# State-space layers, two spatial attentions and multi-scale fusion on a feature map

A Trainium2 kernel in Tile, and a series of changes to it. Each change is traced through the code, then its result is given.

The kernel keeps a padded feature map `xt` in SBUF and takes it through two state-space layers, two attention passes and a multi-scale fusion that writes `out`. The first block treats 32 items (image, layer, 512-pixel chunk) in 32 steps each: a core of `spread_dt`, `spread_dtu`, `decay`, `scan`, `times_b` and `y_pair` runs for item `i`, while `background(i)` places work for items `i - 2` to `i + 2` at numbered steps. Inside `tc.manual_schedule()` each engine keeps the order in which the code calls it, so step numbers and list order decide what stands ahead of what on a queue. Projections share two PSUM slots of tag `mm`; `bc`, `da` and `y` have their own, and SBUF tags such as `h`, `u`, `z` and `tmp` rotate through fixed counts. A tile gets its slot at its first write, and the slot is free once its last reader has finished.

## The inputs

The reference program's inputs, by name, type and shape:

~~~text
x: float32 [2, 128, 64, 64]
L0_conv_embed_w: float32 [128, 128]
L0_conv_embed_b: float32 [128]
L0_conv_outc_w: float32 [128, 128]
L0_conv_outc_b: float32 [128]
L0_conv_ln_g: float32 [2, 128]
L0_conv_ln_b: float32 [2, 128]
L0_conv_in_w: float32 [2, 512, 128]
L0_conv_conv_w: float32 [2, 256, 1, 4]
L0_conv_conv_b: float32 [2, 256]
L0_conv_xproj_w: float32 [2, 40, 256]
L0_conv_dtproj_w: float32 [2, 256, 8]
L0_conv_dtproj_b: float32 [2, 256]
L0_conv_A_log: float32 [2, 256, 16]
L0_conv_ssm_D: float32 [2, 256]
L0_conv_mout_w: float32 [2, 128, 256]
L0_conv_ffn_w1: float32 [2, 512, 128]
L0_conv_ffn_b1: float32 [2, 512]
L0_conv_ffn_w2: float32 [2, 128, 512]
L0_conv_ffn_b2: float32 [2, 128]
L1_conv_Wq: float32 [128, 128, 3, 3]
L1_conv_bq: float32 [128]
L1_conv_Wk: float32 [128, 128, 3, 3]
L1_conv_bk: float32 [128]
L1_conv_Wv: float32 [128, 128, 3, 3]
L1_conv_bv: float32 [128]
L1_conv_Wo: float32 [128, 128, 1, 1]
L1_conv_bo: float32 [128]
L2_conv_wq: float32 [128, 128]
L2_conv_bq: float32 [128]
L2_conv_wk: float32 [128, 128]
L2_conv_bk: float32 [128]
L2_conv_wv: float32 [128, 128]
L2_conv_bv: float32 [128]
L2_conv_gamma: float32 [1]
L3_conv_conv_w: float32 [4, 128, 128, 3, 3]
L3_conv_conv_b: float32 [4, 128]
L3_conv_attn_in_w: float32 [384, 128]
L3_conv_attn_in_b: float32 [384]
L3_conv_attn_out_w: float32 [128, 128]
L3_conv_attn_out_b: float32 [128]
L3_conv_ln_g: float32 [128]
L3_conv_ln_b: float32 [128]
L3_conv_fus_w: float32 [128, 512]
L3_conv_fus_b: float32 [128]
~~~

## The kernel

This version passes the check below.

~~~python
from contextlib import ExitStack
import concourse.bass as bass
from concourse import mybir
from concourse._compat import with_exitstack
F32 = mybir.dt.float32
AF = mybir.ActivationFunctionType
ALU = mybir.AluOpType
AX = mybir.AxisListType
PSUM = bass.MemoryType.PSUM
ACT = mybir.EngineType.Activation
B, C, H, W = 2, 128, 64, 64
N = H * W
P = 128
CH = 512
NCH = N // CH
RPC = CH // W
NL = 2
DS = 16
DI = 2 * C
NJ = DI // P
R = (C + 15) // 16
NX = R + 2 * DS
KC = 4
NH = 8
HD = C // NH
SCALES = (1, 2, 4, 8)
NS = len(SCALES)
LN_EPS = 1e-5
BCB = 2
EXP_LN_SET = "natural_log_exp_and_others"
K_ID, K_CM, K_HS, K_VS, K_ONE = 0, 128, 256, 512, 528
NK = 656
_VEC = [("embed_b", 1), ("outc_b", 1)]
for _l in range(NL):
    _VEC += [
        (f"ln_g{_l}", 1), (f"ln_b{_l}", 1), (f"conv_b{_l}", NJ), (f"dt_b{_l}", NJ), (f"ssm_D{_l}", NJ),
        (f"ffn_b1{_l}", 4), (f"ffn_b2{_l}", 1), (f"A_log{_l}", NJ * DS),
    ]
_VEC += [
    ("bq1", 1), ("bk1", 1), ("bv1", 1), ("bo1", 1), ("bq2", 1), ("bk2", 1), ("bv2", 1), ("gamma", 1),
    ("conv_b3", NS), ("attn_in_b", 3), ("attn_out_b", 1), ("ln_g3", 1), ("ln_b3", 1), ("fus_b", 1),
]
VEC, NV = {}, 0
for _n, _k in _VEC:
    VEC[_n] = NV
    NV += _k
WL_IN, WL_XP, WL_MO, WL_W1, WL_W2 = 0, 512, 592, 848, 1360
NWL = 1872
WS_O, WS_Q, WS_K, WS_V, WS_IN, WS_OUT, WS_FUS = 0, 128, 256, 384, 512, 896, 1024
NWS = 1536
@with_exitstack
def tile_conv_seq(ctx: ExitStack, tc, x, consts, vecs, wemb, wlay, wconv, wdt, wqkv, wsmall, wms, out):
    nc = tc.nc
    kp = ctx.enter_context(tc.tile_pool(name="const", bufs=1))
    kc = kp.tile([P, NK], F32, name="kc")
    vec = kp.tile([P, NV], F32, name="vec")
    we = kp.tile([P, 2, C], F32, name="we")
    ws = kp.tile([P, NWS], F32, name="ws")
    xt = kp.tile([P, B, H + 2, W + 2], F32, name="xt")
    nc.sync.dma_start(kc, consts)
    nc.sync.dma_start(vec, vecs)
    nc.sync.dma_start(we, wemb)
    def xv(b, c):
        return xt[:, b, 1 + c * RPC : 1 + (c + 1) * RPC, 1 : W + 1]
    def rows(ap):
        return ap.rearrange("p (h w) -> p h w", w=W)
    for b in range(B):
        nc.gpsimd.memset(xt[:, b, 0, :], 0.0)
        nc.gpsimd.memset(xt[:, b, H + 1, :], 0.0)
        nc.gpsimd.memset(xt[:, b, 1 : H + 1, 0:1], 0.0)
        nc.gpsimd.memset(xt[:, b, 1 : H + 1, W + 1 : W + 2], 0.0)
    for c in range(NCH):
        nc.sync.dma_start(xv(0, c), x[0, :, c * RPC : (c + 1) * RPC, :])
    ident = kc[:, K_ID : K_ID + P]
    cm = kc[:, K_CM : K_CM + P]
    ones = kc[:, K_ONE : K_ONE + P]
    def v1(name, i=0):
        return vec[:, VEC[name] + i : VEC[name] + i + 1]
    def pick(row, k, m=P):
        return ident[:k, row : row + 1].to_broadcast([k, m])
    def layer_norm(n, src, centred, dst, g, beta, sp, mm, mmtag, stat, stattag):
        var = stat.tile([8, CH], F32, name="var", tag=stattag)
        for i in range(n):
            pc = mm.tile([P, CH], F32, name="pc", tag=mmtag)
            nc.tensor.matmul(pc, lhsT=cm, rhs=src(i), start=True, stop=True)
            nc.vector.tensor_copy(centred(i), pc)
            sq = sp.tile([P, CH], F32, name="sq", tag="sq", bufs=2)
            nc.scalar.activation(sq, pc, AF.Square)
            at = K_VS + 8 - i
            nc.tensor.matmul(var[:n], lhsT=kc[:, at : at + n], rhs=sq, start=(i == 0), stop=(i == n - 1))
        ve = sp.tile([8, CH], F32, name="ve", tag="ve", bufs=1)
        nc.vector.tensor_scalar(ve[:n], var[:n], LN_EPS, None, ALU.add)
        rs = sp.tile([8, CH], F32, name="rs", tag="rs", bufs=1)
        nc.scalar.activation(rs[:n], ve[:n], AF.Ln)
        nc.scalar.activation(rs[:n], rs[:n], AF.Exp, scale=-0.5)
        nt = sp.tile([8, CH], F32, name="nt", tag="sq", bufs=2)
        nc.vector.tensor_tensor(nt[:n], rs[:n], rs[:n], ALU.mult)
        nc.vector.tensor_tensor(nt[:n], nt[:n], ve[:n], ALU.mult)
        nc.vector.tensor_scalar(nt[:n], nt[:n], -0.5, 1.5, ALU.mult, ALU.add)
        nc.vector.tensor_tensor(rs[:n], rs[:n], nt[:n], ALU.mult)
        for i in range(n):
            pr = mm.tile([P, CH], F32, name="pr", tag=mmtag)
            nc.tensor.matmul(pr, lhsT=pick(i, n), rhs=rs[:n], start=True, stop=True)
            nc.vector.scalar_tensor_tensor(dst(i), centred(i), g, pr, ALU.mult, ALU.mult)
            nc.vector.tensor_scalar(dst(i), dst(i), beta, None, ALU.add)
    with ExitStack() as s, tc.manual_schedule():
        wp = s.enter_context(tc.tile_pool(name="l0w", bufs=1))
        sp = s.enter_context(tc.tile_pool(name="l0s", bufs=1))
        mm = s.enter_context(tc.tile_pool(name="l0mm", bufs=2, space=PSUM))
        bc = s.enter_context(tc.tile_pool(name="l0bc", bufs=3, space=PSUM))
        dap = s.enter_context(tc.tile_pool(name="l0da", bufs=2, space=PSUM))
        yp = s.enter_context(tc.tile_pool(name="l0y", bufs=1, space=PSUM))
        sel = wp.tile([P, 32], F32, name="sel")
        nc.vector.tensor_reduce(sel, ident.rearrange("p (q m) -> p m q", q=4), AX.X, ALU.add)
        fsel = wp.tile([P, 4, 4, 32], F32, name="fsel")
        for g in range(4):
            nc.vector.tensor_copy(fsel[:, g], ident[:, 32 * g : 32 * g + 32].unsqueeze(1).to_broadcast([P, 4, 32]))
        bsel = wp.tile([NX, 2 * DS, 32], F32, name="bsel")
        nc.vector.tensor_copy(bsel, ident[:NX, R:NX].unsqueeze(2).to_broadcast([NX, 2 * DS, 32]))
        def four(g):
            return fsel[:, g].rearrange("p q d -> p (q d)")
        def rep(at):
            return bsel[:, at : at + 4].rearrange("p q d -> p (q d)")
        nc.scalar.preload_act_table_set(EXP_LN_SET)
        wl, wu, wd, am = [], [], [], []
        for l in range(NL):
            w = wp.tile([P, NWL], F32, name=f"wl{l}")
            nc.sync.dma_start(w, wlay[l])
            cw = sp.tile([P, KC, DI], F32, name="cw", tag="h", bufs=5)
            nc.sync.dma_start(cw.rearrange("p k d -> p (k d)"), wconv[l : l + 1, :].to_broadcast([P, KC * DI]))
            d = wp.tile([R, DI], F32, name=f"wd{l}")
            nc.sync.dma_start(d, wdt[l])
            u = wp.tile([P, KC, DI], F32, name=f"wu{l}")
            for k in range(KC):
                nc.vector.tensor_tensor(u[:, k, :], w[:, WL_IN : WL_IN + DI], cw[:, k, :], ALU.mult)
            an = wp.tile([P, NJ * DS], F32, name=f"an{l}")
            nc.scalar.activation(an, vec[:, VEC[f"A_log{l}"] : VEC[f"A_log{l}"] + NJ * DS], AF.Exp)
            nc.vector.tensor_scalar(an, an, -1.0, None, ALU.mult)
            a = wp.tile([P, NJ, 4, 4], F32, name=f"am{l}")
            for g in range(4):
                pa = mm.tile([P, NJ, DS], F32, name="pa", tag="mm")
                nc.tensor.matmul(pa.rearrange("p j n -> p (j n)"), lhsT=four(g), rhs=an, start=True, stop=True)
                for q in range(4):
                    at = slice(32 * q, 32 * q + 32)
                    nc.vector.tensor_copy(a[at, :, g, :], pa[at, :, q::4])
            wl.append(w), wu.append(u), wd.append(d), am.append(a)
        for c in range(NCH):
            nc.sync.dma_start(xv(1, c), x[1, :, c * RPC : (c + 1) * RPC, :])
        items = [(b, l, c) for b in range(B) for l in range(NL) for c in range(NCH)]
        NI, NST, NSL = len(items), 8, 32
        st = [{} for _ in items]
        carries = {}
        prev_xn = [None]
        def has(i):
            return 0 <= i < NI
        def vl(name, i, k=0):
            return v1(f"{name}{items[i][1]}", k)
        def tv(i):
            b, _, c = items[i]
            return xv(b, c)
        def mmt(name, p=P):
            return mm.tile([p, CH], F32, name=name, tag="mm")
        def embed(i):
            if items[i][1] == 0:
                st[i]["pe"] = mmt("pe")
                nc.tensor.matmul(st[i]["pe"], lhsT=we[:, 0, :], rhs=tv(i), start=True, stop=True)
        def embed_out(i):
            if items[i][1] == 0:
                nc.scalar.activation(tv(i), rows(st[i].pop("pe")), AF.Identity, bias=v1("embed_b"))
        def ln_centre(w, k, i):
            pc = w["pc", k] = mmt("pc")
            nc.tensor.matmul(pc, lhsT=cm, rhs=tv(i), start=True, stop=True)
        def ln_square(w, k, i):
            if "sq" not in w:
                w["sq"] = sp.tile([P, 2, CH], F32, name="sq", tag="tmp", bufs=2)
                w["cen"] = sp.tile([P, 2, CH], F32, name="cen", tag="cen")
            pc = w.pop(("pc", k))
            nc.scalar.activation(w["sq"][:, k, :], pc, AF.Square)
            nc.scalar.copy(w["cen"][:, k, :], pc)
        def ln_var(w, n):
            var = w["var"] = mmt("var", 2)
            for k in range(n):
                at = K_VS + 8 - k
                nc.tensor.matmul(var[:n], lhsT=kc[:, at : at + n], rhs=w["sq"][:, k, :], start=(k == 0), stop=(k == n - 1))
        def ln_eps(w, n):
            w["ve"] = sp.tile([2, CH], F32, name="ve", tag="ve")
            nc.vector.tensor_scalar(w["ve"][:n], w.pop("var")[:n], LN_EPS, None, ALU.add)
        def ln_rs(w, n):
            w["rs"] = sp.tile([2, CH], F32, name="rs", tag="rs")
            nc.scalar.activation(w["rs"][:n], w["ve"][:n], AF.Ln)
            nc.scalar.activation(w["rs"][:n], w["rs"][:n], AF.Exp, scale=-0.5)
        def ln_newton(w, n):
            rs, ve = w["rs"][:n], w["ve"][:n]
            nt = sp.tile([2, CH], F32, name="nt", tag="nt")
            nc.gpsimd.tensor_tensor(nt[:n], rs, rs, ALU.mult)
            nc.gpsimd.tensor_tensor(nt[:n], nt[:n], ve, ALU.mult)
            nc.gpsimd.tensor_scalar(nt[:n], nt[:n], -0.5, 1.5, ALU.mult, ALU.add)
            nc.gpsimd.tensor_tensor(rs, rs, nt[:n], ALU.mult)
        def ln_spread(w, k, n):
            w["pr", k] = mmt("pr")
            nc.tensor.matmul(w["pr", k], lhsT=pick(k, n), rhs=w["rs"][:n], start=True, stop=True)
        def ln_scale(w, k, i):
            cen = w["cen"][:, k, :]
            nc.vector.scalar_tensor_tensor(cen, cen, vl("ln_g", i), w.pop(("pr", k)), ALU.mult, ALU.mult)
        def ln_shift(w, k, i, second):
            if second:
                dst = st[i]["x2"] = sp.tile([P, CH], F32, name="x2", tag="x2")
            else:
                xn = st[i]["xn"] = sp.tile([P, KC - 1 + CH], F32, name="xn", tag="xn", bufs=2)
                if items[i][2] == 0:
                    nc.gpsimd.memset(xn[:, : KC - 1], 0.0)
                else:
                    nc.gpsimd.tensor_copy(xn[:, : KC - 1], prev_xn[0][:, CH : CH + KC - 1])
                prev_xn[0] = xn
                dst = xn[:, KC - 1 :]
            nc.scalar.activation(dst, w["cen"][:, k, :], AF.Identity, bias=vl("ln_b", i))
        def pu_taps(i, j, ks):
            w = st[i]
            if ks[0] == 0:
                if j == 0:
                    w["u"] = sp.tile([P, NJ, CH], F32, name="u", tag="u", bufs=3)
                w["pu"] = mmt("pu")
            for k in ks:
                nc.tensor.matmul(
                    w["pu"], lhsT=wu[items[i][1]][:, k, j * P : (j + 1) * P], rhs=w["xn"][:, k : k + CH],
                    start=(k == 0), stop=(k == KC - 1),
                )
        def pu_out(i, j):
            nc.scalar.activation(st[i]["u"][:, j, :], st[i].pop("pu"), AF.Identity, bias=vl("conv_b", i, j))
        def pz_mm(i, j):
            if j == 0:
                st[i]["z"] = sp.tile([P, NJ, CH], F32, name="z", tag="z", bufs=2)
            at = WL_IN + DI + j * P
            st[i]["pz"] = mmt("pz")
            nc.tensor.matmul(st[i]["pz"], lhsT=wl[items[i][1]][:, at : at + P], rhs=st[i]["xn"][:, KC - 1 :], start=True, stop=True)
        def pz_out(i, j):
            nc.scalar.copy(st[i]["z"][:, j, :], st[i].pop("pz"))
        def silu(i, n):
            for o in [st[k][key] for k, key in ((n, "u"), (i, "z")) if has(k)]:
                nc.scalar.activation(o, o, AF.Silu)
            nc.scalar.preload_act_table_set(EXP_LN_SET)
        def xproj(i):
            w = st[i]
            pd = w["pd"] = mmt("pd", NX)
            for j in range(NJ):
                at = WL_XP + j * NX
                nc.tensor.matmul(pd, lhsT=wl[items[i][1]][:, at : at + NX], rhs=w["u"][:, j, :], start=(j == 0), stop=(j == NJ - 1))
        def xproj_out(i):
            st[i]["dbl"] = sp.tile([NX, CH], F32, name="dbl", tag="dbl")
            nc.scalar.copy(st[i]["dbl"], st[i].pop("pd"))
        def dtproj(i, j):
            st[i]["pt", j] = mmt("pt")
            nc.tensor.matmul(st[i]["pt", j], lhsT=wd[items[i][1]][:, j * P : (j + 1) * P], rhs=st[i]["dbl"][:R], start=True, stop=True)
        def dt_abs(i, j):
            w = st[i]
            if j == 0:
                w["e"] = sp.tile([P, NJ, CH], F32, name="e", tag="tmp", bufs=2)
                w["dt"] = sp.tile([P, NJ, CH], F32, name="dt", tag="dt", bufs=2)
            pt = w.pop(("pt", j))
            nc.scalar.activation(w["e"][:, j, :], pt, AF.Abs, bias=vl("dt_b", i, j))
            nc.vector.tensor_scalar(w["dt"][:, j, :], pt, vl("dt_b", i, j), 0.0, ALU.add, ALU.max)
        def dt_exp(i):
            w = st[i]
            nc.scalar.activation(w["e"], w["e"], AF.Exp, scale=-1.0)
        def dt_one(i):
            w = st[i]
            w["w1"] = sp.tile([P, NJ, CH], F32, name="w1", tag="tmp", bufs=2)
            nc.scalar.activation(w["w1"], w["e"], AF.Identity, bias=one)
        def dt_rest(i):
            w = st[i]
            nc.vector.scalar_tensor_tensor(w["e"], w["w1"], 1.0, w["e"], ALU.subtract, ALU.subtract)
            nc.scalar.activation(w["w1"], w["w1"], AF.Ln)
        def dt_sum(i):
            w = st[i]
            nc.vector.tensor_tensor(w["dt"], w["dt"], w["e"], ALU.subtract)
        def dt_end(i):
            w = st[i]
            w["dtu"] = sp.tile([P, NJ, CH], F32, name="dtu", tag="dtu")
            nc.gpsimd.tensor_tensor(w["dt"], w["dt"], w["w1"], ALU.add)
            nc.gpsimd.tensor_tensor(w["dtu"], w["dt"], w["u"], ALU.mult)
        def bc_mm(i, q, m):
            w = st[i]
            if m == 0:
                w["bc", q] = sp.tile([P, 4, CH], F32, name=("bb", "cb")[q], tag=("bb", "cb")[q], bufs=BCB)
            w["pb"] = mmt("pb")
            nc.tensor.matmul(w["pb"], lhsT=rep(q * DS + 4 * m), rhs=w["dbl"], start=True, stop=True)
            nc.scalar.copy(w["bc", q][:, m, :], w.pop("pb"))
        def spread_dt(g):
            i, s_ = divmod(g, NST)
            pdt = st[i]["pdt", s_] = bc.tile([P, CH], F32, name="pdt", tag="bc")
            nc.tensor.matmul(pdt, lhsT=four(s_ % 4), rhs=st[i]["dt"][:, s_ // 4, :], start=True, stop=True)
        def spread_dtu(g):
            i, s_ = divmod(g, NST)
            pdu = st[i]["pdu", s_] = bc.tile([P, CH], F32, name="pdu", tag="bc")
            nc.tensor.matmul(pdu, lhsT=four(s_ % 4), rhs=st[i]["dtu"][:, s_ // 4, :], start=True, stop=True)
        def times_b(g):
            i, s_ = divmod(g, NST)
            h = st[i]["h", s_] = sp.tile([P, 4, CH], F32, name="h", tag="h", bufs=5)
            pdu = st[i].pop(("pdu", s_))
            nc.vector.tensor_tensor(h, st[i]["bc", 0], pdu.unsqueeze(1).to_broadcast([P, 4, CH]), ALU.mult)
        def decay(t):
            g, m = divmod(t, 4)
            i, s_ = divmod(g, NST)
            j, gg = divmod(s_, 4)
            da = st[i]["da", s_, m] = dap.tile([P, CH], F32, name="da", tag="da")
            nc.scalar.activation(da, st[i]["pdt", s_], AF.Exp, scale=am[items[i][1]][:, j, gg, m : m + 1])
        def scan(t):
            g, m = divmod(t, 4)
            i, s_ = divmod(g, NST)
            j, gg = divmod(s_, 4)
            b, l, c = items[i]
            if (b, l) not in carries:
                carries[b, l] = sp.tile([P, NJ, 4, 4], F32, name="carry", tag="carry", bufs=2)
                nc.gpsimd.memset(carries[b, l], 0.0)
            h, da = st[i]["h", s_], st[i].pop(("da", s_, m))
            nc.vector.tensor_tensor_scan(h[:, m, :], da, h[:, m, :], carries[b, l][:, j, gg, m : m + 1], ALU.mult, ALU.add)
            if m == 3:
                nc.gpsimd.tensor_copy(carries[b, l][:, j, gg, :].unsqueeze(2), h[:, :, CH - 1 : CH])
                nc.gpsimd.tensor_tensor(h, h, st[i]["bc", 1], ALU.mult)
        def y_pair(g):
            i, s_ = divmod(g, NST)
            j, gg = divmod(s_, 4)
            if gg == 0:
                st[i]["py", j] = yp.tile([P, CH], F32, name="py", tag="y")
            py = st[i]["py", j]
            for m in range(4):
                for k in range(2):
                    r = 32 * (gg + k)
                    nc.tensor.matmul(
                        py[r : r + 32, :], lhsT=sel, rhs=st[i]["h", s_ + k][:, m, :], start=(m == 0), stop=(m == 3),
                        tile_position=(0, r),
                    )
        def y_out(i, j):
            u = st[i]["u"][:, j, :]
            nc.vector.scalar_tensor_tensor(u, u, vl("ssm_D", i, j), st[i].pop(("py", j)), ALU.mult, ALU.add)
        def gate(i):
            nc.gpsimd.tensor_tensor(st[i]["z"], st[i]["z"], st[i]["u"], ALU.mult)
        def mix_out(i):
            po = st[i]["po"] = mmt("po")
            for j in range(NJ):
                at = WL_MO + j * P
                nc.tensor.matmul(po, lhsT=wl[items[i][1]][:, at : at + P], rhs=st[i]["z"][:, j, :], start=(j == 0), stop=(j == NJ - 1))
        def mix_add(i):
            nc.vector.tensor_tensor(tv(i), tv(i), rows(st[i].pop("po")), ALU.add)
        def ffn_up(i, f):
            w = st[i]
            if f == 0:
                w["hid"] = sp.tile([P, 4, CH], F32, name="hid", tag="h", bufs=5)
            ph = mmt("ph")
            at = WL_W1 + f * P
            nc.tensor.matmul(ph, lhsT=wl[items[i][1]][:, at : at + P], rhs=w["x2"], start=True, stop=True)
            nc.scalar.activation(w["hid"][:, f, :], ph, AF.Identity, bias=vl("ffn_b1", i, f))
        def gelu(i):
            nc.scalar.activation(st[i]["hid"], st[i]["hid"], AF.Gelu)
            nc.scalar.preload_act_table_set(EXP_LN_SET)
        def ffn_down(i, fs):
            if fs[0] == 0:
                st[i]["pf"] = mmt("pf")
            for f in fs:
                at = WL_W2 + f * P
                nc.tensor.matmul(st[i]["pf"], lhsT=wl[items[i][1]][:, at : at + P], rhs=st[i]["hid"][:, f, :], start=(f == 0), stop=(f == 3))
        def ffn_add(i):
            b, l, c = items[i]
            if l == NL - 1:
                xr = st[i]["xr"] = sp.tile([P, CH], F32, name="xr", tag="xr")
                nc.sync.dma_start(xr, x[b, :, c * RPC : (c + 1) * RPC, :].rearrange("c h w -> c (h w)"))
            nc.vector.scalar_tensor_tensor(tv(i), rows(st[i].pop("pf")), vl("ffn_b2", i), tv(i), ALU.add, ALU.add)
        def out_mm(i):
            if items[i][1] == NL - 1:
                st[i]["po"] = mmt("po2")
                nc.tensor.matmul(st[i]["po"], lhsT=we[:, 1, :], rhs=tv(i), start=True, stop=True)
        def out_add(i):
            if items[i][1] == NL - 1:
                nc.vector.scalar_tensor_tensor(tv(i), rows(st[i].pop("po")), v1("outc_b"), rows(st[i].pop("xr")), ALU.add, ALU.add)
            st[i].clear()
        def background(i):
            todo = [[] for _ in range(NSL)]
            def at(t, f, *a):
                todo[t].append((f, a))
            n, p, q, r = i + 1, i - 1, i - 2, i + 2
            if has(q):
                at(3, gelu, q)
                at(6, ffn_down, q, (0, 1)), at(7, ffn_down, q, (2, 3)), at(9, ffn_add, q)
                at(11, out_mm, q), at(12, out_add, q)
            if has(p):
                at(6, y_out, p, 1), at(6, gate, p)
                at(8, mix_out, p), at(10, mix_add, p)
            if has(n):
                at(0, pu_taps, n, 0, (0, 1)), at(1, pu_taps, n, 0, (2, 3)), at(2, pu_out, n, 0)
                at(3, pu_taps, n, 1, (0, 1)), at(4, pu_taps, n, 1, (2, 3)), at(5, pu_out, n, 1)
                at(14, xproj, n), at(15, xproj_out, n)
                at(16, dtproj, n, 0), at(17, dt_abs, n, 0), at(17, dtproj, n, 1), at(18, dt_abs, n, 1)
                at(19, dt_exp, n), at(20, dt_one, n), at(21, dt_rest, n), at(22, dt_sum, n), at(22, dt_end, n)
                for m in range(4):
                    at(22 + m, bc_mm, n, 0, m)
                    at(26 + m, bc_mm, n, 1, m)
            if has(i):
                at(1, pz_mm, i, 0), at(3, pz_out, i, 0)
                at(5, pz_mm, i, 1), at(6, pz_out, i, 1)
            if has(i) or has(n):
                at(11, silu, i, n)
            pair = [(k, second) for k, second in ((p, True), (r, False)) if has(k)]
            if has(r):
                at(10, embed, r), at(11, embed_out, r)
            w, m = {}, len(pair)
            for k, (it, second) in enumerate(pair):
                at(12 + k, ln_centre, w, k, it)
                at(13 + k, ln_square, w, k, it)
                at(27, ln_spread, w, k, m), at(28, ln_scale, w, k, it)
                at(29, ln_shift, w, k, it, second)
            if pair:
                at(15, ln_var, w, m), at(16, ln_eps, w, m), at(18, ln_rs, w, m), at(19, ln_newton, w, m)
            if has(p):
                for f in range(4):
                    at(30 + f // 2, ffn_up, p, f)
            if has(i):
                at(23, y_out, i, 0)
            return todo
        one = wp.tile([P, 1], F32, name="one")
        nc.gpsimd.memset(one, 1.0)
        NG, NT = NI * NST, NI * NSL
        for i in range(-2, NI + 2):
            todo = background(i)
            for t_ in range(NSL):
                t = i * NSL + t_
                g, m = divmod(t, 4)
                if m == 0 and 0 <= g + 1 < NG:
                    spread_dt(g + 1)
                if m == 2 and 0 <= g + 1 < NG:
                    spread_dtu(g + 1)
                if m == 0 and g % 2 == 1 and 0 <= g - 3 < NG:
                    y_pair(g - 3)
                if 0 <= t + 2 < NT:
                    decay(t + 2)
                if 0 <= t < NT:
                    scan(t)
                if m == 3 and 0 <= g + 1 < NG:
                    times_b(g + 1)
                for f, a in todo[t_]:
                    f(*a)
    wbig = ctx.enter_context(tc.tile_pool(name="wbig", bufs=1))
    wq = wbig.tile([P, 3, 9, C], F32, name="wq", tag="wbig")
    nc.sync.dma_start(wq, wqkv)
    nc.sync.dma_start(ws, wsmall)
    QG = 256
    with ExitStack() as s:
        sp = s.enter_context(tc.tile_pool(name="ats", bufs=1))
        pss = s.enter_context(tc.tile_pool(name="atps", bufs=2, space=PSUM))
        pst = s.enter_context(tc.tile_pool(name="atpt", bufs=2, space=PSUM))
        psa = s.enter_context(tc.tile_pool(name="atpa", bufs=1, space=PSUM))
        psm = s.enter_context(tc.tile_pool(name="atpm", bufs=1, space=PSUM))
        def attention(b, project, biases, scale, finish):
            q = sp.tile([P, N], F32, name="q", tag="q")
            k = sp.tile([P, N], F32, name="k", tag="k")
            vt = sp.tile([P, N // P, C], F32, name="vt", tag="vt")
            for which in (1, 2, 0):
                for c2 in range(NCH // 2):
                    pp = pss.tile([P, 2, CH], F32, name="pp", tag="s")
                    for i in range(2):
                        project(which, 2 * c2 + i, pp[:, i, :])
                    if which < 2:
                        dst = (q, k)[which][:, c2 * 2 * CH : (c2 + 1) * 2 * CH].rearrange("p (a f) -> p a f", a=2)
                        nc.scalar.activation(dst, pp, AF.Identity, bias=biases[which])
                        continue
                    vs = sp.tile([P, 2, CH], F32, name="vs", tag="vs", bufs=1)
                    nc.scalar.activation(vs, pp, AF.Identity, bias=biases[which])
                    for i in range(2):
                        pt = pst.tile([P, 4, P], F32, name="pvt", tag="t")
                        for a in range(4):
                            nc.tensor.transpose(pt[:, a, :], vs[:, i, a * P : (a + 1) * P], ident)
                        at = (2 * c2 + i) * 4
                        nc.vector.tensor_copy(vt[:, at : at + 4, :], pt)
            for grp in range(N // QG):
                pts = [sp.tile([P, 4, QG], F32, name="pt", tag="pt", bufs=10) for _ in range(NCH)]
                rec = sp.tile([P, 2], F32, name="rec", tag="rec", bufs=2)
                for it in range(QG // P):
                    qa = grp * QG + it * P
                    sc = sp.tile([P, N], F32, name="sc", tag="sc", bufs=3)
                    mx = sp.tile([P, NCH // 2], F32, name="mx", tag="mx", bufs=3)
                    for c2 in range(NCH // 2):
                        pq = pss.tile([P, 2, CH], F32, name="pq", tag="s")
                        for i in range(2):
                            at = (2 * c2 + i) * CH
                            nc.tensor.matmul(pq[:, i, :], lhsT=q[:, qa : qa + P], rhs=k[:, at : at + CH], start=True, stop=True)
                        dst = sc[:, c2 * 2 * CH : (c2 + 1) * 2 * CH].rearrange("p (a f) -> p a f", a=2)
                        nc.vector.tensor_scalar(dst, pq, 1.0, None, ALU.mult, ALU.max, accum_out=mx[:, c2 : c2 + 1])
                    nm = sp.tile([P, 1], F32, name="nm", tag="nm", bufs=3)
                    nc.vector.tensor_reduce(nm, mx, AX.X, ALU.max)
                    nc.vector.tensor_scalar(nm, nm, -scale, None, ALU.mult)
                    sm = sp.tile([P, 1], F32, name="sm", tag="sm", bufs=3)
                    nc.scalar.activation(sc, sc, AF.Exp, bias=nm, scale=scale, accum_out=sm)
                    nc.vector.reciprocal(rec[:, it : it + 1], sm)
                    for c in range(NCH):
                        pt = pst.tile([P, 4, P], F32, name="ptt", tag="t")
                        for a in range(4):
                            at = c * CH + a * P
                            nc.tensor.transpose(pt[:, a, :], sc[:, at : at + P], ident)
                        nc.vector.tensor_copy(pts[c][:, :, it * P : (it + 1) * P], pt)
                po = psa.tile([P, QG], F32, name="po", tag="acc")
                for jt in range(N // P):
                    nc.tensor.matmul(po, lhsT=vt[:, jt, :], rhs=pts[jt // 4][:, jt % 4, :], start=(jt == 0), stop=(jt == N // P - 1))
                pr = psm.tile([P, QG], F32, name="pr", tag="m")
                for it in range(QG // P):
                    dg = sp.tile([P, P], F32, name="dg", tag="dg", bufs=2)
                    nc.vector.tensor_scalar(dg, ident, rec[:, it : it + 1], None, ALU.mult)
                    nc.tensor.matmul(pr[:, it * P : (it + 1) * P], lhsT=ones, rhs=dg, start=True, stop=True)
                rb = sp.tile([P, QG], F32, name="rb", tag="rb", bufs=2)
                nc.scalar.copy(rb, pr)
                on = sp.tile([P, QG], F32, name="on", tag="on", bufs=2)
                nc.vector.tensor_tensor(on, po, rb, ALU.mult)
                finish(grp, on)
        def xg(b, grp):
            r = QG // W
            return xt[:, b, 1 + grp * r : 1 + (grp + 1) * r, 1 : W + 1]
        for b in range(B):
            def project(which, c, ps, b=b):
                for tap in range(9):
                    dy, dx = divmod(tap, 3)
                    rhs = xt[:, b, c * RPC + dy : (c + 1) * RPC + dy, dx : dx + W]
                    nc.tensor.matmul(ps, lhsT=wq[:, which, tap, :], rhs=rhs, start=(tap == 0), stop=(tap == 8))
            def finish(grp, on, b=b):
                p2 = psm.tile([P, QG], F32, name="p2", tag="m")
                nc.tensor.matmul(p2, lhsT=ws[:, WS_O : WS_O + C], rhs=on, start=True, stop=True)
                nc.vector.scalar_tensor_tensor(xg(b, grp), rows(p2), v1("bo1"), xg(b, grp), ALU.add, ALU.add)
            attention(b, project, [v1("bq1"), v1("bk1"), v1("bv1")], float(C) ** -0.5, finish)
        wm = wbig.tile([P, NS, 9, C], F32, name="wm", tag="wbig")
        nc.sync.dma_start(wm, wms)
        for b in range(B):
            def project(which, c, ps, b=b):
                at = WS_Q + which * C
                nc.tensor.matmul(ps, lhsT=ws[:, at : at + C], rhs=xv(b, c), start=True, stop=True)
            def finish(grp, on, b=b):
                nc.vector.scalar_tensor_tensor(xg(b, grp), rows(on), v1("gamma"), xg(b, grp), ALU.mult, ALU.add)
            attention(b, project, [v1("bq2"), v1("bk2"), v1("bv2")], 1.0, finish)
    with ExitStack() as s:
        sp = s.enter_context(tc.tile_pool(name="mss", bufs=1))
        mm = s.enter_context(tc.tile_pool(name="msmm", bufs=3, space=PSUM))
        st = s.enter_context(tc.tile_pool(name="msst", bufs=1, space=PSUM))
        pbp = s.enter_context(tc.tile_pool(name="mspb", bufs=2, space=PSUM))
        pac = s.enter_context(tc.tile_pool(name="mspa", bufs=2, space=PSUM))
        spread = sp.tile([P, NS, NS, P], F32, name="spread")
        for si in range(NS):
            for ti in range(NS):
                r = si * 32 + ti
                src = ident[:, r : r + 4 * (NH - 1) + 1 : 4].unsqueeze(2).to_broadcast([P, NH, HD])
                nc.vector.tensor_copy(spread[:, si, ti, :].rearrange("p (h d) -> p h d", h=NH), src)
        for b in range(B):
            up, dif = {}, {}
            prev, off, cnt = xt[:, b], 1, 1
            for si in range(1, NS):
                sc_ = SCALES[si]
                hh = H // sc_
                t1 = sp.tile([P, 2 * hh, hh], F32, name=f"t1_{si}", tag="prod", bufs=2)
                sm = sp.tile([P, hh, hh], F32, name=f"sm_{si}", tag=f"sum{si}")
                e = off + 2 * hh
                nc.vector.tensor_tensor(t1, prev[:, off:e, off:e:2], prev[:, off:e, off + 1 : e : 2], ALU.add)
                nc.vector.tensor_tensor(sm, t1[:, 0 : 2 * hh : 2, :], t1[:, 1 : 2 * hh : 2, :], ALU.add)
                xs = sp.tile([P, hh + 2, hh + 2], F32, name=f"xs_{si}", tag=f"xs{si}")
                nc.gpsimd.memset(xs, 0.0)
                nc.vector.tensor_scalar(xs[:, 1 : hh + 1, 1 : hh + 1], sm, 1.0 / (sc_ * sc_), None, ALU.mult)
                prev, off = sm, 0
                fl = sp.tile([P, hh, hh], F32, name=f"fl_{si}", tag="res")
                rn = min(hh, CH // hh)
                for r0 in range(0, hh, rn):
                    pc = mm.tile([P, CH], F32, name="pcs", tag="mm")
                    pcv = pc[:, : rn * hh]
                    for tap in range(9):
                        dy, dx = divmod(tap, 3)
                        nc.tensor.matmul(
                            pcv, lhsT=wm[:, si, tap, :], rhs=xs[:, r0 + dy : r0 + dy + rn, dx : dx + hh],
                            start=(tap == 0), stop=(tap == 8),
                        )
                    nc.scalar.activation(
                        fl[:, r0 : r0 + rn, :], pcv.rearrange("p (h w) -> p h w", w=hh), AF.Identity, bias=v1("conv_b3", si)
                    )
                df = sp.tile([P, hh - 1, hh], F32, name=f"df_{si}", tag="prod", bufs=2)
                nc.vector.tensor_tensor(df, fl[:, 1:, :], fl[:, : hh - 1, :], ALU.subtract)
                ru = up[si] = sp.tile([P, H, hh], F32, name=f"ru_{si}", tag=f"ru{si}")
                half = sc_ // 2
                nc.vector.tensor_copy(ru[:, :half, :], fl[:, 0:1, :].to_broadcast([P, half, hh]))
                nc.vector.tensor_copy(ru[:, H - half :, :], fl[:, hh - 1 : hh, :].to_broadcast([P, half, hh]))
                for kk in range(half, half + sc_):
                    wgt = (kk + 0.5) / sc_ - 0.5
                    end = kk + sc_ * (hh - 2) + 1
                    nc.vector.scalar_tensor_tensor(ru[:, kk:end:sc_, :], df, wgt, fl[:, : hh - 1, :], ALU.mult, ALU.add)
                dc = dif[si] = sp.tile([P, H, hh - 1], F32, name=f"dc_{si}", tag=f"dc{si}")
                nc.vector.tensor_tensor(dc, ru[:, :, 1:], ru[:, :, : hh - 1], ALU.subtract)
            def features(c):
                f = sp.tile([P, NS, CH], F32, name="f", tag="f", bufs=2)
                pf = mm.tile([P, CH], F32, name="pf0", tag="mm")
                for tap in range(9):
                    dy, dx = divmod(tap, 3)
                    rhs = xt[:, b, c * RPC + dy : (c + 1) * RPC + dy, dx : dx + W]
                    nc.tensor.matmul(pf, lhsT=wm[:, 0, tap, :], rhs=rhs, start=(tap == 0), stop=(tap == 8))
                nc.scalar.activation(f[:, 0, :], pf, AF.Identity, bias=v1("conv_b3", 0))
                r0, r1 = c * RPC, (c + 1) * RPC
                for si in range(1, NS):
                    sc_ = SCALES[si]
                    hh, half = W // sc_, sc_ // 2
                    fv = rows(f[:, si, :])
                    ru, dc = up[si][:, r0:r1, :], dif[si][:, r0:r1, :]
                    nc.vector.tensor_copy(fv[:, :, :half], ru[:, :, 0:1].to_broadcast([P, RPC, half]))
                    nc.vector.tensor_copy(fv[:, :, W - half :], ru[:, :, hh - 1 : hh].to_broadcast([P, RPC, half]))
                    for kk in range(half, half + sc_):
                        wgt = (kk + 0.5) / sc_ - 0.5
                        end = kk + sc_ * (hh - 2) + 1
                        nc.vector.scalar_tensor_tensor(fv[:, :, kk:end:sc_], dc, wgt, ru[:, :, : hh - 1], ALU.mult, ALU.add)
                qkv = []
                for m in range(3):
                    o = sp.tile([P, NS, CH], F32, name=f"qkv{m}", tag=f"qkv{m}", bufs=2 if m == 2 else 1)
                    for si in range(NS):
                        pq = mm.tile([P, CH], F32, name="pqkv", tag="mm")
                        at = WS_IN + m * C
                        nc.tensor.matmul(pq, lhsT=ws[:, at : at + C], rhs=f[:, si, :], start=True, stop=True)
                        nc.scalar.activation(o[:, si, :], pq, AF.Identity, bias=v1("attn_in_b", m))
                    qkv.append(o)
                return f, qkv
            def mix(c, f, qkv):
                q, k, v = qkv
                psc = pac.tile([P, CH], F32, name="psc", tag="acc")
                for si in range(NS):
                    pr = sp.tile([P, NS, CH], F32, name="prod", tag="prod", bufs=2)
                    nc.gpsimd.tensor_tensor(pr, k, q[:, si : si + 1, :].to_broadcast([P, NS, CH]), ALU.mult)
                    for ti in range(NS):
                        at = K_HS + P - (si * 32 + ti)
                        nc.tensor.matmul(
                            psc, lhsT=kc[:, at : at + P], rhs=pr[:, ti, :],
                            start=(si == 0 and ti == 0), stop=(si == NS - 1 and ti == NS - 1),
                        )
                ssb = sp.tile([P, CH], F32, name="ssb", tag="sq", bufs=2)
                nc.scalar.copy(ssb, psc)
                pt = mm.tile([P, CH], F32, name="pst", tag="mm")
                for a in range(4):
                    nc.tensor.transpose(pt[:, a * P : (a + 1) * P], ssb[:, a * P : (a + 1) * P], ident)
                g4 = CH // NS
                ptv = pt.rearrange("p (g t) -> p g t", t=NS)
                mx = sp.tile([P, g4], F32, name="mx4", tag="mx4")
                nc.vector.tensor_reduce(mx, ptv, AX.X, ALU.max)
                ex = sp.tile([P, g4, NS], F32, name="ex", tag="ex")
                nc.vector.tensor_tensor(ex, ptv, mx.unsqueeze(2).to_broadcast([P, g4, NS]), ALU.subtract)
                nc.scalar.activation(ex, ex, AF.Exp, scale=float(HD) ** -0.5)
                sm = sp.tile([P, g4], F32, name="sm4", tag="sm4")
                nc.vector.tensor_reduce(sm, ex, AX.X, ALU.add)
                nc.vector.reciprocal(sm, sm)
                nc.vector.tensor_tensor(ex, ex, sm.unsqueeze(2).to_broadcast([P, g4, NS]), ALU.mult)
                exf = ex.rearrange("p g t -> p (g t)")
                pb = mm.tile([P, CH], F32, name="ptb", tag="mm")
                for a in range(4):
                    nc.tensor.transpose(pb[:, a * P : (a + 1) * P], exf[:, a * P : (a + 1) * P], ident)
                at_ = sp.tile([P, CH], F32, name="at", tag="at")
                nc.scalar.copy(at_, pb)
                res = sp.tile([P, NS, CH], F32, name="res", tag="res", bufs=1)
                for si in range(NS):
                    po = pac.tile([P, CH], F32, name="po3", tag="acc")
                    for ti in range(NS):
                        pw = pbp.tile([P, CH], F32, name="pw", tag="pb")
                        nc.tensor.matmul(pw, lhsT=spread[:, si, ti, :], rhs=at_, start=True, stop=True)
                        ov = sp.tile([P, CH], F32, name="ov", tag="ov", bufs=3)
                        nc.vector.tensor_tensor(ov, v[:, ti, :], pw, ALU.mult)
                        nc.tensor.matmul(po, lhsT=ws[:, WS_OUT : WS_OUT + C], rhs=ov, start=(ti == 0), stop=(ti == NS - 1))
                    nc.vector.scalar_tensor_tensor(res[:, si, :], po, v1("attn_out_b"), f[:, si, :], ALU.add, ALU.add)
                def rv(i):
                    return res[:, i, :]
                layer_norm(NS, rv, rv, rv, v1("ln_g3"), v1("ln_b3"), sp, mm, "mm", st, "stat")
                pf = pac.tile([P, CH], F32, name="pfus", tag="acc")
                for si in range(NS):
                    at = WS_FUS + si * C
                    nc.tensor.matmul(pf, lhsT=ws[:, at : at + C], rhs=rv(si), start=(si == 0), stop=(si == NS - 1))
                ot = sp.tile([P, CH], F32, name="ot", tag="ot", bufs=2)
                nc.scalar.activation(ot, pf, AF.Identity, bias=v1("fus_b"))
                nc.sync.dma_start(out[b, :, c * RPC : (c + 1) * RPC, :].rearrange("c h w -> c (h w)"), ot)
            nxt = features(0)
            for c in range(NCH):
                cur = nxt
                if c + 1 < NCH:
                    nxt = features(c + 1)
                mix(c, *cur)
def _layout(i):
    import numpy as np
    def cols(a):
        a = a.reshape(-1, P, *a.shape[1:])
        return np.moveaxis(a, 1, 0).reshape(P, -1)
    f = {k[8:] if k.startswith("L0_conv_") else k: np.asarray(v) for k, v in i.items()}
    v = {"embed_b": f["embed_b"], "outc_b": f["outc_b"]}
    for l in range(NL):
        for name, key in (
            ("ln_g", "ln_g"), ("ln_b", "ln_b"), ("conv_b", "conv_b"), ("dt_b", "dtproj_b"), ("ssm_D", "ssm_D"),
            ("ffn_b1", "ffn_b1"), ("ffn_b2", "ffn_b2"), ("A_log", "A_log"),
        ):
            v[f"{name}{l}"] = f[key][l]
    for n in "qkvo":
        v[f"b{n}1"] = f[f"L1_conv_b{n}"]
    for n in "qkv":
        v[f"b{n}2"] = f[f"L2_conv_b{n}"]
    v["gamma"] = np.broadcast_to(f["L2_conv_gamma"], (P,))
    v["conv_b3"] = f["L3_conv_conv_b"].reshape(-1)
    for n in ("attn_in_b", "attn_out_b", "fus_b"):
        v[n] = f["L3_conv_" + n]
    v["ln_g3"], v["ln_b3"] = f["L3_conv_ln_g"], f["L3_conv_ln_b"]
    wlay = np.stack([
        np.concatenate([
            f["in_w"][l].T, cols(f["xproj_w"][l].T), cols(f["mout_w"][l].T), f["ffn_w1"][l].T, cols(f["ffn_w2"][l].T),
        ], axis=1)
        for l in range(NL)
    ])
    wsmall = [f["L1_conv_Wo"][:, :, 0, 0].T] + [f[f"L2_conv_w{n}"].T for n in "qkv"]
    wsmall += [f["L3_conv_attn_in_w"].T, f["L3_conv_attn_out_w"].T, cols(f["L3_conv_fus_w"].T)]
    consts = np.zeros((P, NK), np.float32)
    ch = np.arange(P)
    consts[ch, K_ID + ch] = 1.0
    consts[:, K_CM : K_CM + P] = np.eye(P) - 1.0 / P
    consts[ch, K_HS + P + 4 * (ch // HD)] = 1.0
    consts[:, K_VS + 8] = 1.0 / P
    consts[:, K_ONE : K_ONE + P] = 1.0
    return {
        "x": f["x"],
        "consts": consts,
        "vecs": np.concatenate([cols(v[n]) for n, _ in _VEC], axis=1),
        "wemb": np.stack([f["embed_w"].T, f["outc_w"].T], axis=1),
        "wlay": wlay,
        "wconv": f["conv_w"][:, :, 0, :].transpose(0, 2, 1).reshape(NL, KC * DI),
        "wdt": f["dtproj_w"].transpose(0, 2, 1),
        "wqkv": np.stack([f[f"L1_conv_W{n}"].transpose(1, 2, 3, 0).reshape(C, 9, C) for n in "qkv"], axis=1),
        "wsmall": np.concatenate(wsmall, axis=1),
        "wms": f["L3_conv_conv_w"].transpose(2, 0, 3, 4, 1).reshape(C, NS, 9, C),
    }
_ORDER = ["x", "consts", "vecs", "wemb", "wlay", "wconv", "wdt", "wqkv", "wsmall", "wms"]
def kernel(**inputs):
    import numpy as np
    import concourse.bacc as bacc
    import concourse.tile as tile
    from concourse.bass_utils import run_bass_kernel_spmd as run
    nc = bacc.Bacc("TRN2", target_bir_lowering=False, num_devices=1)
    laid = _layout(inputs)
    arrays, args = {}, []
    for name in _ORDER:
        a = np.ascontiguousarray(laid[name])
        arrays[f"in_{name}"] = a
        args.append(nc.dram_tensor(f"in_{name}", a.shape, mybir.dt.from_np(a.dtype), kind="ExternalInput").ap())
    args.append(nc.dram_tensor("out_0", (B, C, H, W), F32, kind="ExternalOutput").ap())
    with tile.TileContext(nc) as tc:
        tile_conv_seq(tc, *args)
    r = run(nc, [arrays], core_ids=[0])
    return r.results[0]["out_0"]
~~~

## The check

Each version is built for the chip and then run in the instruction-level simulator with its race detector on. The run must end, and the outputs must be finite and agree with the reference within bounds. A version can fail by a data race (a PSUM bank conflict among them), a semaphore race, a deadlock, NaN or inf, wrong values, a read of memory that it has not written, or a refusal by the build. The simulator fills memory that was never written with NaN and refuses most reads of bytes that still belong to an earlier tile. Tile gives a tile its slot at its first write; tiles of one tag take their slots in the order in which the code first writes them, while other ready work may be reordered; a deadlock over slots is found when the kernel is built.

## Change 1, to the kernel above

~~~diff
--- before.py
+++ after.py
@@ -404,12 +404,12 @@
                 at(10, embed, r), at(11, embed_out, r)
             w, m = {}, len(pair)
             for k, (it, second) in enumerate(pair):
-                at(12 + k, ln_centre, w, k, it)
-                at(13 + k, ln_square, w, k, it)
+                at(12 + 2 * k, ln_centre, w, k, it)
+                at(13 + 2 * k, ln_square, w, k, it)
                 at(27, ln_spread, w, k, m), at(28, ln_scale, w, k, it)
                 at(29, ln_shift, w, k, it, second)
             if pair:
-                at(15, ln_var, w, m), at(16, ln_eps, w, m), at(18, ln_rs, w, m), at(19, ln_newton, w, m)
+                at(17, ln_var, w, m), at(18, ln_eps, w, m), at(19, ln_rs, w, m), at(22, ln_newton, w, m)
             if has(p):
                 for f in range(4):
                     at(30 + f // 2, ffn_up, p, f)
~~~

The change spreads the layer-norm steps out: the second `ln_centre` and `ln_square` come one step later, and `ln_var`, `ln_eps`, `ln_rs` and `ln_newton` also move later. Two things are to be checked: whether `pc`, `pd`, `pt` and `var` obtain the two `mm` slots in their new order without a circular wait, and whether `sq` frees its `tmp` slot before `w1` needs one beside `e`.

From step 12 the `mm` tag serves, in code order, `pc` for `k = 0` (12), `pd` and `pc` for `k = 1` (14), `pt` for `j = 0` (16), `pt` for `j = 1` and `var` (17). `out_add`, listed first at 12, has ended `po2`. `ln_square` at 13 ends the first `pc`; `xproj_out` and `ln_square` at 15 end the next two; `dt_abs` at 17 stands before the second `dtproj` and ends the first `pt`. At most two of these are live, and each reader that frees a slot for them is written before the write that needs it. `decay(t + 2)` waits for `scan(t)`, written after it, but that scan needs only `da`, `h` and a carry from earlier lines, and the Vector work ahead of it belongs to earlier steps. No circle forms.

In `tmp`, `sq` is last read by `ln_var` at 17, and `e` takes the other slot at 17, keeping it until `dt_sum` at 22. `dt_one` first writes `w1` at 20, after `ln_var`, so `w1` takes the slot of `sq`.

Verdict: it passes the check.

Result: the version passed the check.

## Change 2, to the kernel above

~~~diff
--- before.py
+++ after.py
@@ -235,9 +235,9 @@
             nc.tensor.matmul(st[i]["pz"], lhsT=wl[items[i][1]][:, at : at + P], rhs=st[i]["xn"][:, KC - 1 :], start=True, stop=True)
         def pz_out(i, j):
             nc.scalar.copy(st[i]["z"][:, j, :], st[i].pop("pz"))
-        def silu(i, n):
-            for o in [st[k][key] for k, key in ((n, "u"), (i, "z")) if has(k)]:
-                nc.scalar.activation(o, o, AF.Silu)
+        def silu(i):
+            for k in "uz":
+                nc.scalar.activation(st[i][k], st[i][k], AF.Silu)
             nc.scalar.preload_act_table_set(EXP_LN_SET)
         def xproj(i):
             w = st[i]
@@ -387,18 +387,16 @@
                 at(8, mix_out, p), at(10, mix_add, p)
             if has(n):
                 at(0, pu_taps, n, 0, (0, 1)), at(1, pu_taps, n, 0, (2, 3)), at(2, pu_out, n, 0)
+                at(1, pz_mm, n, 0), at(3, pz_out, n, 0)
                 at(3, pu_taps, n, 1, (0, 1)), at(4, pu_taps, n, 1, (2, 3)), at(5, pu_out, n, 1)
+                at(5, pz_mm, n, 1), at(6, pz_out, n, 1)
+                at(11, silu, n)
                 at(14, xproj, n), at(15, xproj_out, n)
                 at(16, dtproj, n, 0), at(17, dt_abs, n, 0), at(17, dtproj, n, 1), at(18, dt_abs, n, 1)
                 at(19, dt_exp, n), at(20, dt_one, n), at(21, dt_rest, n), at(22, dt_sum, n), at(22, dt_end, n)
                 for m in range(4):
                     at(22 + m, bc_mm, n, 0, m)
                     at(26 + m, bc_mm, n, 1, m)
-            if has(i):
-                at(1, pz_mm, i, 0), at(3, pz_out, i, 0)
-                at(5, pz_mm, i, 1), at(6, pz_out, i, 1)
-            if has(i) or has(n):
-                at(11, silu, i, n)
             pair = [(k, second) for k, second in ((p, True), (r, False)) if has(k)]
             if has(r):
                 at(10, embed, r), at(11, embed_out, r)
~~~

The change computes `z` one item earlier, running `pz_mm`, `pz_out` and `silu` for item `n` alongside `u` instead of for item `i`. Two things are to be checked: whether `pu` and `pz` rotate through the two `mm` slots without a circular wait, and whether `pz_out` at step 3 can get one of two `z` slots given that `gate` and `mix_out` read item `p`'s `z` at steps 6 and 8.

Taken in code order, `pu` for `j = 0` lives from step 0 to `pu_out` at 2, `pz` for `j = 0` from 1 to `pz_out` at 3, `pu` for `j = 1` from 3 to 5, and `pz` for `j = 1` from 5 to 6. No more than two overlap, so `mm` turns over as long as Activation keeps reading.

A `z` tile is now first written by `pz_out(n, 0)` at step 3 and last read by `mix_out` at step 8 two iterations later, when its item is `p`. At `i = 1` items 0 and 1 hold both `z` slots when item 2 needs a third. Activation stops at `pz_out(2, 0)`, waiting for `mix_out(0)`. Tensor reaches `pz_mm(2, 1)` at step 5, three steps before `mix_out(0)`, and needs an `mm` slot. One is held by item 2's first `pz`, read by the stopped `pz_out(2, 0)`; the other by its second `pu`, read by `pu_out(2, 1)` behind it on Activation. Each engine waits for the other.

Verdict: it deadlocks.

Result: the version deadlocked.

~~~text
DeadlockException: Deadlock detected!
Tile xr_4018 (needed by I-4019, InstDMACopy from kernel.py::366) is waiting for a slot of tag 'xr' (without tag= or offset=, a tile's tag is its name) of pool 'l0s' (bufs=1); all of that tag's slots are held by xr_3684.
Tile z_640 (needed by I-656, InstTensorCopy from kernel.py::237) is waiting for a slot of tag 'z' (without tag= or offset=, a tile's tag is its name) of pool 'l0s' (bufs=2); all of that tag's slots are held by z_233, z_353.
Tile pz_679 (needed by I-680, InstMatmult from kernel.py::235) is waiting for a slot of tag 'mm' of pool 'l0mm' (bufs=2); all of that tag's slots are held by pu_657, pz_641.
If the tiles on a line above must be live at the same time, raise bufs= for their tag or give some of them another tag.
  line 739, in kernel: with tile.TileContext(nc) as tc:
~~~

## Change 3, to the kernel above

~~~diff
--- before.py
+++ after.py
@@ -126,7 +126,7 @@
         for l in range(NL):
             w = wp.tile([P, NWL], F32, name=f"wl{l}")
             nc.sync.dma_start(w, wlay[l])
-            cw = sp.tile([P, KC, DI], F32, name="cw", tag="h", bufs=5)
+            cw = sp.tile([P, KC, DI], F32, name="cw", tag="h", bufs=6)
             nc.sync.dma_start(cw.rearrange("p k d -> p (k d)"), wconv[l : l + 1, :].to_broadcast([P, KC * DI]))
             d = wp.tile([R, DI], F32, name=f"wd{l}")
             nc.sync.dma_start(d, wdt[l])
@@ -218,7 +218,7 @@
             w = st[i]
             if ks[0] == 0:
                 if j == 0:
-                    w["u"] = sp.tile([P, NJ, CH], F32, name="u", tag="u", bufs=3)
+                    w["u"] = sp.tile([P, NJ, CH], F32, name="u", tag="u", bufs=2)
                 w["pu"] = mmt("pu")
             for k in ks:
                 nc.tensor.matmul(
@@ -229,7 +229,7 @@
             nc.scalar.activation(st[i]["u"][:, j, :], st[i].pop("pu"), AF.Identity, bias=vl("conv_b", i, j))
         def pz_mm(i, j):
             if j == 0:
-                st[i]["z"] = sp.tile([P, NJ, CH], F32, name="z", tag="z", bufs=2)
+                st[i]["z"] = sp.tile([P, NJ, CH], F32, name="z", tag="z")
             at = WL_IN + DI + j * P
             st[i]["pz"] = mmt("pz")
             nc.tensor.matmul(st[i]["pz"], lhsT=wl[items[i][1]][:, at : at + P], rhs=st[i]["xn"][:, KC - 1 :], start=True, stop=True)
@@ -295,7 +295,7 @@
             nc.tensor.matmul(pdu, lhsT=four(s_ % 4), rhs=st[i]["dtu"][:, s_ // 4, :], start=True, stop=True)
         def times_b(g):
             i, s_ = divmod(g, NST)
-            h = st[i]["h", s_] = sp.tile([P, 4, CH], F32, name="h", tag="h", bufs=5)
+            h = st[i]["h", s_] = sp.tile([P, 4, CH], F32, name="h", tag="h", bufs=6)
             pdu = st[i].pop(("pdu", s_))
             nc.vector.tensor_tensor(h, st[i]["bc", 0], pdu.unsqueeze(1).to_broadcast([P, 4, CH]), ALU.mult)
         def decay(t):
@@ -345,7 +345,7 @@
         def ffn_up(i, f):
             w = st[i]
             if f == 0:
-                w["hid"] = sp.tile([P, 4, CH], F32, name="hid", tag="h", bufs=5)
+                w["hid"] = sp.tile([P, 4, CH], F32, name="hid", tag="h", bufs=6)
             ph = mmt("ph")
             at = WL_W1 + f * P
             nc.tensor.matmul(ph, lhsT=wl[items[i][1]][:, at : at + P], rhs=w["x2"], start=True, stop=True)
@@ -380,28 +380,31 @@
             n, p, q, r = i + 1, i - 1, i - 2, i + 2
             if has(q):
                 at(3, gelu, q)
-                at(6, ffn_down, q, (0, 1)), at(7, ffn_down, q, (2, 3)), at(9, ffn_add, q)
-                at(11, out_mm, q), at(12, out_add, q)
+                at(5, ffn_down, q, (0, 1))
+                at(6, ffn_down, q, (2, 3))
+                at(8, ffn_add, q)
+                at(10, out_mm, q)
+                at(13, out_add, q)
             if has(p):
                 at(6, y_out, p, 1), at(6, gate, p)
                 at(8, mix_out, p), at(10, mix_add, p)
             if has(n):
                 at(0, pu_taps, n, 0, (0, 1)), at(1, pu_taps, n, 0, (2, 3)), at(2, pu_out, n, 0)
-                at(3, pu_taps, n, 1, (0, 1)), at(4, pu_taps, n, 1, (2, 3)), at(5, pu_out, n, 1)
+                at(4, pu_taps, n, 1, (0, 1)), at(5, pu_taps, n, 1, (2, 3)), at(6, pu_out, n, 1)
                 at(14, xproj, n), at(15, xproj_out, n)
-                at(16, dtproj, n, 0), at(17, dt_abs, n, 0), at(17, dtproj, n, 1), at(18, dt_abs, n, 1)
-                at(19, dt_exp, n), at(20, dt_one, n), at(21, dt_rest, n), at(22, dt_sum, n), at(22, dt_end, n)
+                at(16, dtproj, n, 0), at(17, dtproj, n, 1)
+                at(17, dt_abs, n, 0), at(18, dt_abs, n, 1)
+                at(20, dt_exp, n), at(21, dt_one, n), at(22, dt_rest, n), at(23, dt_sum, n), at(23, dt_end, n)
                 for m in range(4):
                     at(22 + m, bc_mm, n, 0, m)
                     at(26 + m, bc_mm, n, 1, m)
             if has(i):
-                at(1, pz_mm, i, 0), at(3, pz_out, i, 0)
-                at(5, pz_mm, i, 1), at(6, pz_out, i, 1)
+                at(9, pz_mm, i, 0), at(10, pz_out, i, 0), at(10, pz_mm, i, 1), at(11, pz_out, i, 1)
             if has(i) or has(n):
-                at(11, silu, i, n)
+                at(12, silu, i, n)
             pair = [(k, second) for k, second in ((p, True), (r, False)) if has(k)]
             if has(r):
-                at(10, embed, r), at(11, embed_out, r)
+                at(9, embed, r), at(10, embed_out, r)
             w, m = {}, len(pair)
             for k, (it, second) in enumerate(pair):
                 at(12 + k, ln_centre, w, k, it)
~~~

The change gives `h` six slots, `u` two and `z` one, and retimes the feed-forward, `u`, `z`, `silu`, `dt` and embed steps. Two things are to be checked: whether `pu_out` at step 2 can get a `u` slot without waiting on work queued behind it, given `gate` for item `p` at step 6, and whether `mix_out` finishes with `z` before `pz_out` writes the next.

`pu_out(n, 0)` first writes `u` at step 2, and `gate` for item `p` is the last reader of an older `u`, at step 6. At `i = 1` items 0 and 1 hold both slots, so Activation's `pu_out(2, 0)` waits for `gate(0)`. That GpSimd product reads the `u` half that `y_out(0, 1)` updates on Vector, also at step 6. Vector must first pass `scan(37)` at step 5, which reads the `da` of `decay(37)`. That decay belongs to step 3 and stands behind `pu_out(2, 0)` on Activation; the last decay ahead of `pu_out(2, 0)` is `decay(36)`, of step 2. The circle is closed. Tensor stops at step 8 on `spread_dt(11)`: the three `bc` slots hold `pdt` of group 9, still wanted by `decay(37)`, and `pdt` and `pdu` of group 10.

For `z`, now with one slot, `mix_out` at step 8 stands before `pz_out(i, 0)` at 10, so the old tile ends before the new one begins. The circle over `u` is what stops the schedule.

Verdict: it deadlocks.

Result: the version deadlocked.

~~~text
DeadlockException: Deadlock detected!
Tile xr_3997 (needed by I-3998, InstDMACopy from kernel.py::366) is waiting for a slot of tag 'xr' (without tag= or offset=, a tile's tag is its name) of pool 'l0s' (bufs=1); all of that tag's slots are held by xr_3663.
Tile u_623 (needed by I-637, InstActivation from kernel.py::229) is waiting for a slot of tag 'u' (without tag= or offset=, a tile's tag is its name) of pool 'l0s' (bufs=2); all of that tag's slots are held by u_227, u_336.
Tile pdt_681 (needed by I-682, InstMatmult from kernel.py::291) is waiting for a slot of tag 'bc' of pool 'l0bc' (bufs=3); all of that tag's slots are held by pdt_618, pdt_645, pdu_666.
If the tiles on a line above must be live at the same time, raise bufs= for their tag or give some of them another tag.
  line 744, in kernel: with tile.TileContext(nc) as tc:
~~~

## Change 4, to the kernel above

~~~diff
--- before.py
+++ after.py
@@ -424,21 +424,22 @@
             for t_ in range(NSL):
                 t = i * NSL + t_
                 g, m = divmod(t, 4)
-                if m == 0 and 0 <= g + 1 < NG:
-                    spread_dt(g + 1)
+                if m == 0 and 0 <= g + 2 < NG:
+                    spread_dt(g + 2)
                 if m == 2 and 0 <= g + 1 < NG:
                     spread_dtu(g + 1)
                 if m == 0 and g % 2 == 1 and 0 <= g - 3 < NG:
                     y_pair(g - 3)
-                if 0 <= t + 2 < NT:
-                    decay(t + 2)
                 if 0 <= t < NT:
                     scan(t)
+                if 0 <= t + 3 < NT:
+                    decay(t + 3)
                 if m == 3 and 0 <= g + 1 < NG:
                     times_b(g + 1)
                 for f, a in todo[t_]:
                     f(*a)
     wbig = ctx.enter_context(tc.tile_pool(name="wbig", bufs=1))
+    ws = wbig.tile([P, NWS], F32, name="ws")
     wq = wbig.tile([P, 3, 9, C], F32, name="wq", tag="wbig")
     nc.sync.dma_start(wq, wqkv)
     nc.sync.dma_start(ws, wsmall)
~~~

The change issues `spread_dt` two groups ahead and `decay` three steps ahead, after `scan`, and allocates another `ws` in `wbig`. Two things are to be checked: whether `decay(t + 3)` can wait for one of two `da` slots without Vector work before `scan(t + 1)`, such as `dt_abs`, needing later Activation work, and whether both `ws` allocations fit SBUF beside the attention tiles.

`decay(t + 3)` stands after `scan(t)`, when `da` of `t + 1` and `t + 2` fill both slots, so Activation waits for `scan(t + 1)`. Between those scans Vector runs the background of step `t`. Vector's part of `dt_abs` at 17 and 18 reads `pt`, whose products need `dbl` copied at 15. `dt_rest` at 21 reads `w1`, written by `dt_one` at 20. Neither needs Activation work behind the waiting decay.

`ws = kp.tile([P, NWS], F32, name="ws")` remains, and the new `ws` puts another 1536 fp32, 6 KiB, into `wbig`. Both pools are entered on `ctx` and stay open. `kc`, `vec`, `we`, `ws` and `xt` take 2624 + 444 + 1024 + 6144 + 34848 bytes, 44 KiB. `wbig` takes 18 KiB for `wm` plus 6. The Trainium skill's "SBUF — State Buffer" leaves about 208 KiB per partition, so some 140 KiB remain. Pool `ats` needs 48 for `q`, `k`, `vt`, 4 for `vs`, 40 for ten `pt`, 48 for three `sc` and 5 for `dg`, `rb`, `on`: 145 KiB. It cannot be placed.

Verdict: the build refuses it.

Result: the version was refused by the build.

~~~text
ValueError: Not enough space for pool "ats" with 145.34375 kb per partition, max_allocated=0 in MemoryType.SB. There was 139.8125 kb per partition left
  Pool allocated at kernel.py:448
  line 743, in kernel: tile_conv_seq(tc, *args)
~~~

## Change 5, to the kernel above

~~~diff
--- before.py
+++ after.py
@@ -380,8 +380,11 @@
             n, p, q, r = i + 1, i - 1, i - 2, i + 2
             if has(q):
                 at(3, gelu, q)
-                at(6, ffn_down, q, (0, 1)), at(7, ffn_down, q, (2, 3)), at(9, ffn_add, q)
-                at(11, out_mm, q), at(12, out_add, q)
+                at(5, ffn_down, q, (0, 1))
+                at(6, ffn_down, q, (2, 3))
+                at(8, ffn_add, q)
+                at(10, out_mm, q)
+                at(13, out_add, q)
             if has(p):
                 at(6, y_out, p, 1), at(6, gate, p)
                 at(8, mix_out, p), at(10, mix_add, p)
~~~

The change issues `ffn_down`, `ffn_add` and `out_mm` one step earlier and `out_add` one step later. Two things are to be checked: whether `pf`, allocated at step 5 beside `pu` and `pz`, gets one of the two `mm` slots without a circular wait, and whether `pe` and both `pc` tiles can still be served while `out_mm`'s `po2` holds a slot until step 13.

`pu` for `j = 1` is written at step 3 in the slot that `pu_out` freed at 2, and `pz_out(i, 0)` at 3 ends the first `pz`. Step 5 lists `ffn_down`, `pu_out(n, 1)`, `pz_mm(i, 1)`: `pf` takes the free slot, `pu_out` ends `pu`, and the second `pz` replaces it. `pz_out` at 6 ends `pz`; `ffn_add` at 8, listed before `mix_out`, ends `pf`. `gelu` at 3 precedes `ffn_down`. Each slot is freed by an earlier line, so no circle forms.

At step 10 `out_mm` comes first and puts `po2` beside `po`; `mix_add` then ends `po`, and `embed` puts `pe` there. `embed_out` at 11 ends `pe`, so `pc` for `k = 0` has that slot at 12. At 13 `out_add` ends `po2` and `ln_square` ends that `pc`, both listed before `ln_centre` for `k = 1`. Beside `po2` there is never more than one live tile. `out_mm` reads `tv(q)` two steps after `ffn_add` writes it, and `xr` ends at 13, before the next one at step 8.

Verdict: it passes the check.

Result: the version passed the check.
